# A change to a kernel

A Trainium2 kernel in raw Bass. Each change is traced through the code before it is run; then its result is given, and at the end why.

## The inputs

From the reference program:

~~~python
kernel_name = 'mk_decoder_postln_d1_seqx_r8_56c187'
~~~

The reference program's inputs, by name, type and shape:

~~~text
x: float32 [16, 128, 128]
ctx_1024: float32 [16, 128, 128]
L0_attn_W_Q: float32 [16, 64, 128]
L0_attn_b_Q: float32 [16, 64]
L0_attn_W_K: float32 [16, 64, 128]
L0_attn_b_K: float32 [16, 64]
L0_attn_W_V: float32 [16, 64, 128]
L0_attn_b_V: float32 [16, 64]
L0_attn_W_O: float32 [16, 128, 64]
L0_attn_b_O: float32 [128]
L0_xattn_Wq: float32 [1024, 128]
L0_xattn_bq: float32 [1024]
L0_xattn_Wk: float32 [1024, 128]
L0_xattn_bk: float32 [1024]
L0_xattn_Wv: float32 [1024, 128]
L0_xattn_bv: float32 [1024]
L0_xattn_Wo: float32 [128, 1024]
L0_xattn_bo: float32 [128]
L0_ffn_routing_token: float32 [128]
L0_ffn_light_gamma: float32 [128]
L0_ffn_light_w1: float32 [128, 64]
L0_ffn_light_b1: float32 [64]
L0_ffn_light_w2: float32 [64, 128]
L0_ffn_light_b2: float32 [128]
L0_ffn_heavy_gamma: float32 [128]
L0_ffn_heavy_w1: float32 [128, 512]
L0_ffn_heavy_b1: float32 [512]
L0_ffn_heavy_w2: float32 [512, 128]
L0_ffn_heavy_b2: float32 [128]
~~~

## The kernel

This version passes the check below. Parts that the changes do not touch are left out, as marked.

~~~python
from contextlib import ExitStack
import concourse.bass as bass
from concourse import mybir
B, T, D = 16, 128, 128
H, DH = 16, 64
HD = H * DH
NC = HD // 128
HALF = T // 2
IH, J, K = 2, 4, 8
FH, FL = 512, 64
NF = FH // 128 + 1
GB = 4
BANK = 512
EPS = 1e-5
NG = B // GB
def build(nc, x_nat, x_t, ctx_t, w_qk, w_v, w_o, b_qk, b_v, b_o,
          w2_q, w2_k, w2_v, w2_o, b2_q, b2_k, b2_v, b2_o,
          w_up, g_light, g_heavy, w_down, w_down_light, b_up, bd_light, bd_heavy,
          ident_in, perm_in, mask_in, out):
    fp32 = mybir.dt.float32
    fp32r = mybir.dt.float32r
    ALU = mybir.AluOpType
    ACT = mybir.ActivationFunctionType
    AX = mybir.AxisListType
    ctx = ExitStack()
    with ctx:
        def sb(name, shape, dtype=fp32):
            return ctx.enter_context(nc.sbuf_tensor(name, shape, dtype))
        def sem(name):
            return ctx.enter_context(nc.semaphore(name))
# ... lines 31 to 36 left out
        wo2 = sb("wo2", [128, K * D])
# ... lines 38 to 48 left out
        bdl_row = sb("bdl_row", [128, D])
        bdh_row = sb("bdh_row", [128, D])
        gam = sb("gam", [128, 2])
        ident = sb("ident", [128, 128])
        perm = sb("perm", [128, 128])
        mask = sb("mask", [128, K])
        minus_half = sb("minus_half", [128, 4])
        eps = sb("eps", [128, 4])
        xg, xg_hi, xg_lo = sb("xg", [128, GB * T]), sb("xg_hi", [128, GB * T], fp32r), sb("xg_lo", [128, GB * T], fp32r)
        cg, cg_hi, cg_lo = sb("cg", [128, GB * T]), sb("cg_hi", [128, GB * T], fp32r), sb("cg_lo", [128, GB * T], fp32r)
        xres = [sb(f"xres{i}", [T, D]) for i in range(2)]
        qt = sb("qt", [128, NC * GB * T])
        kt = sb("kt", [128, NC * GB * T])
# ... lines 62 to 66 left out
        pt = sb("pt", [T, H * T])
        ot = sb("ot", [128, NC * T])
        t1 = sb("t1", [T, D])
        st1 = sb("st1", [T, 6])
        mv1 = sb("mv1", [T, 2])
        ve1 = sb("ve1", [T, 1])
        rs1 = sb("rs1", [T, 1])
        x1 = sb("x1", [T, D])
        x1b = [sb(f"x1b{i}", [T, D]) for i in range(2)]
        x1t = sb("x1t", [128, T])
        qb = sb("qb", [128, HALF * 2 * H])
        kt2 = sb("kt2", [128, GB * H * HALF])
        v2s = sb("v2s", [T, HD])
        v2 = sb("v2", [128, J * 2 * IH * DH])
        s2 = sb("s2", [128, IH * K * H])
        mx2 = sb("mx2", [128, IH * K])
        sum2 = sb("sum2", [128, IH * K])
        inv2 = sb("inv2", [128, IH * K])
        pb = sb("pb", [128, IH * J * 2 * K * H])
        ot2 = sb("ot2", [128, K * H * 8])
        t2 = sb("t2", [T, D])
        st2 = sb("st2", [T, 6])
        mv2 = sb("mv2", [T, 2])
        ve2 = sb("ve2", [T, 1])
        rs2 = sb("rs2", [T, 1])
        x2 = sb("x2", [T, D])
        sq = sb("sq", [T, D])
        ss = sb("ss", [T, 1])
        ssm = sb("ssm", [T, 1])
        rn = sb("rn", [T, 1])
        xn = sb("xn", [T, D])
        x2b = sb("x2b", [T, B * D])
        xnt = sb("xnt", [128, B * T])
        ht = [qt[:, c * GB * T:(c + 1) * GB * T] for c in range(NF)]
        t3 = sb("t3", [T, GB * D])
        st3 = sb("st3", [T, GB * 6])
        mv3 = sb("mv3", [T, GB * 2])
        ve3 = sb("ve3", [T, GB])
        rs3 = sb("rs3", [T, GB])
        wqk, wv, wk2, wv2 = pb, pt, ot2, v2
        ps = ctx.enter_context(nc.psum_tensor("ps", [128, 8 * BANK], fp32))
        def bank(n, cols=BANK, banks=1):
            return ps[:, n * BANK:n * BANK + (banks - 1) * BANK + cols]
        T_BANK = [7, 0, 1, 6]
        V_BANK = [7, 0]
        PV_BANK = [1, 6]
        S_BANK = [7, 0, 1, 6]
        V2, O, PT2, X1T, PV2, Q2, O2, S2 = [2, 3], 4, 5, 2, [3, 4], [5, 2], 3, 4
        BLOCK_BANKS = {"A": [3, 4, 5, 2], "B": [2, 3, 4, 5], "C": [2, 3, 4, 5], "D": [2, 3, 4, 5],
                       "E": [2, 3, 4, 5], "F": [2, 3, 4, 5]}
        def dve_count(group, blk, r):
            return 8 * group + 2 * "ABCD".index(blk) + r + 1
        def k2_dve_count(group, blk, r):
            return 4 * group + 2 * "EF".index(blk) + r + 1
        def k2_act_count(group, blk, r):
            return 4 * group + 2 * "EF".index(blk) + r - 1
        def k2_half(c, h2, pp, kt2, src):
            return (kt2[64 * pp:64 * pp + 64, :].rearrange("p (b g t) -> p b g t", b=GB, g=H)[:, :, 2 * c + h2, :],
                    src.rearrange("p (b e t) -> p b e t", b=GB, e=2)[64 * h2:64 * h2 + 64, :, pp, :])
        def ot2_half(ih):
            return (ot2[:].rearrange("p (k h e) -> p k h e", k=K, h=H)[:, :, :, ih * J:(ih + 1) * J].rearrange("p k h j -> p j k h"),
                    bank(PV2[ih]).rearrange("p (j k h) -> p j k h", j=J, k=K))
        def act_count(group, blk, r):
            return 8 * group + 2 * "ABCD".index(blk) + r - 1
        H_BANK, X2T_BANK, Y_BANK = [0, 1], 6, 7
        in_xres = [sem(f"in_xres{i}") for i in range(2)]
# ... lines 133 to 140 left out
        in_perm = sem("in_perm")
        in_wk2 = sem("in_wk2")
        in_wq2 = sem("in_wq2")
        in_bqk2 = sem("in_bqk2")
        in_wv2 = sem("in_wv2")
        in_bv2 = sem("in_bv2")
        in_mask = sem("in_mask")
        in_wo2 = sem("in_wo2")
        in_bo2 = sem("in_bo2")
        in_ffn = sem("in_ffn")
        v2_moved = sem("v2_moved")
        out_stored = sem("out_stored")
        x_hi, x_lo, c_hi, c_lo, w_hi, w_lo = (sem(n) for n in ("x_hi", "x_lo", "c_hi", "c_lo", "w_hi", "w_lo"))
# ... lines 154 to 163 left out
        q2_ready, v2s_ready, s2_ready = (sem(n) for n in ("q2_ready", "v2s_ready", "s2_ready"))
        mx2_ready, sub2_ready, exp2_ready, sum2_ready, inv2_ready, p2_ready = (
            sem(n) for n in ("mx2_ready", "sub2_ready", "exp2_ready", "sum2_ready", "inv2_ready", "p2_ready"))
        pb_ready, ot2_by_act, ot2_by_dve = sem("pb_ready"), sem("ot2_by_act"), sem("ot2_by_dve")
        sum2x_ready, stats2_ready, mv2_ready, ve2_ready, rs2_ready = (
            sem(n) for n in ("sum2x_ready", "stats2_ready", "mv2_ready", "ve2_ready", "rs2_ready"))
        x2_ready, ss_ready, ssm_ready, rn_ready, xn_ready, xnt_ready, x2b_ready = (
            sem(n) for n in ("x2_ready", "ss_ready", "ssm_ready", "rn_ready", "xn_ready", "xnt_ready", "x2b_ready"))
        zeroed, half_set, bq_scaled, wup_scaled, bd_summed = (sem(n) for n in ("zeroed", "half_set", "bq_scaled", "wup_scaled", "bd_summed"))
        ht_ready, y_read, stats3_ready, mv3_ready, ve3_ready, rs3_ready, out_ready = (
            sem(n) for n in ("ht_ready", "y_read", "stats3_ready", "mv3_ready", "ve3_ready", "rs3_ready", "out_ready"))
        block = ctx.enter_context(nc.Block())
        FIRST_LOOPED, LAST_LOOPED, LAST = 3, 14, B + 1
        def run_steps(eng, step):
            for s in range(FIRST_LOOPED):
                step(s, s // 2, s // GB, s % GB, s < B, 1 <= s <= B, s >= 2)
            with eng.Fori(0, (LAST_LOOPED + 1 - FIRST_LOOPED) // GB) as i:
                for n in range(FIRST_LOOPED, FIRST_LOOPED + GB):
                    step(GB * i + n, GB // 2 * i + n // 2, i + n // GB, n % GB, True, True, True)
            for s in range(LAST_LOOPED + 1, LAST):
                step(s, s // 2, s // GB, s % GB, s < B, 1 <= s <= B, s >= 2)
        SPLITS = ([(wqk, wqk_hi, wqk_lo, u, in_wqk[u]) for u in range(4)] + [(wv, wv_hi, wv_lo, u, in_wv) for u in range(2)] +
# ... lines 186 to 188 left out
        def _(sp):
            sp.dma_start(xg[:], x_t[0]).then_inc(in_xg, 16)
            for u in range(4):
                sp.dma_start(wqk[:, u * BANK:(u + 1) * BANK], w_qk[:, u * BANK:(u + 1) * BANK]).then_inc(in_wqk[u], 16)
            sp.dma_start(wv[:, 0:HD], w_v).then_inc(in_wv, 16)
            sp.dma_start(cg[:], ctx_t[0]).then_inc(in_cg, 16)
            for tile, src, s_in in ((wk2[:], w2_k, in_wk2), (bk2[:], b2_k, in_bqk2), (bq2[:], b2_q, in_bqk2),
                                    (ident[:], ident_in, in_ident), (wv2[:], w2_v, in_wv2), (bv[:], b_v, in_bv),
                                    (wo[:], w_o, in_wo), (perm[:], perm_in, in_perm), (wq2[:], w2_q, in_wq2),
                                    (xres[1][:], x_nat[1], in_xres[1]), (mask[:], mask_in, in_mask), (wo2[:], w2_o, in_wo2)):
                sp.dma_start(tile, src).then_inc(s_in, 16)
            def step(s, h, g, phase, a, bc, d):
                b_par = 1 - phase % 2
                if phase == 3 and not isinstance(s, int):
                    sp.wait_ge(x_lo, g + 1)
                    sp.dma_start(xg[:], x_t[bass.ds(g + 1, 1)].rearrange("g p t -> p (g t)")).then_inc(in_xg, 16)
                    sp.wait_ge(c_lo, g + 1)
                    sp.dma_start(cg[:], ctx_t[bass.ds(g + 1, 1)].rearrange("g p t -> p (g t)")).then_inc(in_cg, 16)
                if a and bc and not (isinstance(s, int) and s == B - 1):
                    sp.wait_ge(sum1_ready, s)
                    sp.dma_start(xres[b_par][:], x_nat[bass.ds(s + 1, 1)].rearrange("b p t -> p (b t)")).then_inc(in_xres[b_par], 16)
                if bc:
                    if d:
                        sp.wait_ge(mm_pv2, 2 * s - 2)
                    else:
                        sp.wait_ge(v2s_ready, 2 * s)
                    for j in range(J):
                        for pp in range(2):
                            for ih in range(IH):
                                first = pp * HALF + ih * K * J + j
                                col = ((j * 2 + pp) * IH + ih) * DH
                                sp.dma_start(v2[:, col:col + DH],
                                             v2s[first:first + (K - 1) * J + 1:J, :].rearrange("k (g d) -> k g d", g=H)
                                             ).then_inc(v2_moved, 16)
            run_steps(sp, step)
            with sp.Fori(0, B // GB) as g:
                sp.wait_ge(out_ready, g + 1)
                sp.dma_start(out[bass.ds(g * GB, GB)].rearrange("b t d -> t b d"),
                             x2b[:, bass.ds(g * (GB * D), GB * D)].rearrange("t (b d) -> t b d", b=GB)
                             ).then_inc(out_stored, 16)
            sp.wait_ge(out_stored, 16 * (B // GB))
        @block.gpsimd
        def _(pool):
            nc.gpsimd.memset(minus_half[:], -0.5).then_inc(half_set, 1)
            nc.gpsimd.memset(eps[:], EPS).then_inc(half_set, 1)
            nc.gpsimd.memset(qb[:], 0.0).then_inc(zeroed, 1)
            pool.dma_start(bo_row[:], b_o.partition_broadcast(128)).then_inc(in_bo, 16)
            pool.dma_start(bo2_row[:], b2_o.partition_broadcast(128)).then_inc(in_bo2, 16)
            pool.dma_start(bv2_row[:], b2_v.partition_broadcast(128)).then_inc(in_bv2, 16)
            for tile, src in ((bdl_row[:], bd_light.partition_broadcast(128)), (bdh_row[:], bd_heavy.partition_broadcast(128)),
                              (gam[:, 0:1], g_light), (gam[:, 1:2], g_heavy), (wup[:], w_up),
                              (wdn[:], w_down), (wdl[:], w_down_light), (bup[:], b_up)):
                pool.dma_start(tile, src).then_inc(in_ffn, 16)
            pool.wait_ge(in_bo, 16)
            pool.wait_ge(in_ffn, 8 * 16)
            nc.gpsimd.tensor_tensor(bdl_row[:], bdl_row[:], bdh_row[:], ALU.add).then_inc(bd_summed, 1)
            pool.wait_ge(bd_summed, 1)
            pool.wait_ge(half_set, 2)
            pool.wait_ge(in_bo2, 16)
            s2v = s2[:].rearrange("p (i g) -> p i g", g=H)
            def softmax2(s):
                pool.wait_ge(mx2_ready, s - 1)
                nc.gpsimd.tensor_tensor(s2v, s2v, mx2[:].unsqueeze(2).to_broadcast([128, IH * K, H]),
                                        ALU.subtract).then_inc(sub2_ready, 1)
                pool.wait_ge(inv2_ready, s - 1)
                nc.gpsimd.tensor_tensor(s2v, s2v, inv2[:].unsqueeze(2).to_broadcast([128, IH * K, H]),
                                        ALU.mult).then_inc(p2_ready, 1)
            def rstd2(s):
                pool.wait_ge(mv2_ready, s - 1)
                nc.gpsimd.tensor_tensor(ve2[:], mv2[:, 1:2], eps[:, 0:1], ALU.add).then_inc(ve2_ready, 1)
                pool.wait_ge(ve2_ready, s - 1)
                nc.gpsimd.tensor_tensor(rs2[:], ve2[:], minus_half[:, 0:1], ALU.pow).then_inc(rs2_ready, 1)
            def rms2(s):
                pool.wait_ge(ssm_ready, s - 1)
                nc.gpsimd.tensor_tensor(rn[:], ssm[:], minus_half[:, 0:1], ALU.pow).then_inc(rn_ready, 1)
                nc.gpsimd.tensor_tensor(x2b[:, bass.ds((s - 2) * D, D)], x2[:], bdl_row[:], ALU.add).then_inc(x2b_ready, 1)
            def step(s, h, g, phase, a, bc, d):
                par, b_par = phase % 2, 1 - phase % 2
                if a:
                    pool.wait_ge(in_xres[par], 16 * (h + 1))
                    nc.gpsimd.tensor_tensor(xres[par][:], xres[par][:], bo_row[:], ALU.add).then_inc(xres_ready, 1)
                if d:
                    softmax2(s)
                if bc:
                    pool.wait_ge(mv1_ready, s)
                    nc.gpsimd.tensor_tensor(ve1[:], mv1[:, 1:2], eps[:, 0:1], ALU.add).then_inc(ve1_ready, 1)
                    pool.wait_ge(ve1_ready, s)
                    nc.gpsimd.tensor_tensor(rs1[:], ve1[:], minus_half[:, 0:1], ALU.pow).then_inc(rs1_ready, 1)
                    pool.wait_ge(x1_ready, s)
                    nc.gpsimd.tensor_tensor(x1b[b_par][:], x1[:], bo2_row[:], ALU.add).then_inc(x1b_ready, 1)
                for half in range(2):
                    if a:
                        pool.wait_ge(inv_ready, 2 * s + half + 1)
                        ph = p[:, half * 8 * T:(half + 1) * 8 * T].rearrange("q (h k) -> q h k", h=8)
                        nc.gpsimd.tensor_tensor(ph, ph, row_inv[:, 8 * half:8 * half + 8].unsqueeze(2).to_broadcast([T, 8, T]),
                                                ALU.mult).then_inc(p_ready, 1)
                if d:
                    rstd2(s)
                    rms2(s)
# ... lines 288 to 299 left out
        def _(act):
            act.dma_start(bqk[:], b_qk).then_inc(in_bqk, 16)
            act.dma_start(xres[0][:], x_nat[0]).then_inc(in_xres[0], 16)
            def split_hi(n):
                tile, hi, _, u, loaded = SPLITS[n]
                act.wait_ge(loaded, 16)
                nc.scalar.activation(hi[:, u * BANK:(u + 1) * BANK], tile[:, u * BANK:(u + 1) * BANK], ACT.Copy).then_inc(w_hi, 1)
            def x_high(group):
                act.wait_ge(in_xg, 16 * group + 16)
                nc.scalar.activation(xg_hi[:], xg[:], ACT.Copy).then_inc(x_hi, 1)
            def c_high(group):
                act.wait_ge(in_cg, 16 * group + 16)
                nc.scalar.activation(cg_hi[:], cg[:], ACT.Copy).then_inc(c_hi, 1)
            def qk_out(group, blk):
                for r in (2, 3):
                    u = 4 * "ABCD".index(blk) + r
                    dst = (qt if u < NC else kt)[:, (u % NC) * GB * T:(u % NC + 1) * GB * T]
                    act.wait_ge(mm_qk, 16 * group + u + 1)
                    nc.scalar.activation(dst, bank(BLOCK_BANKS[blk][r]), ACT.Identity, bias=bqk[:, u:u + 1],
                                         scale=DH ** -0.5 if u < NC else 1.0).then_inc(qk_by_act, 1)
            def k2_out(group, blk):
                for r in (2, 3):
                    c = 4 * "EF".index(blk) + r
                    act.wait_ge(mm_k2, 8 * group + c + 1)
                    for h2 in range(2):
                        for pp in range(2):
                            dst, src = k2_half(c, h2, pp, kt2, bank(BLOCK_BANKS[blk][r]))
                            last = nc.scalar.activation(dst, src, ACT.Identity, bias=bk2[64 * h2:64 * h2 + 64, c:c + 1])
                    last.then_inc(k2_by_act, 1)
            def exp2(s):
                act.wait_ge(sub2_ready, s - 1)
                nc.scalar.activation(s2[:], s2[:], ACT.Exp, scale=DH ** -0.5).then_inc(exp2_ready, 1)
            def regrouped(s):
                act.wait_ge(mm_pv2, 2 * (s - 2) + 1)
                dst, src = ot2_half(0)
                nc.scalar.activation(dst, src, ACT.Copy).then_inc(ot2_by_act, 1)
            def normed_x2(s):
                act.wait_ge(rn_ready, s - 1)
                nc.scalar.activation(xn[:], x2[:], ACT.Copy, scale=rn[:, 0:1]).then_inc(xn_ready, 1)
            def x2_transposed(s, where):
                act.wait_ge(mm_x2t, s - 1)
                nc.scalar.activation(xnt[:, bass.ds((s - 2) * T, T)], bank(where, T), ACT.Copy).then_inc(xnt_ready, 1)
            def step(s, h, g, phase, a, bc, d):
                par, b_par = phase % 2, 1 - phase % 2
                def transposed(u):
                    act.wait_ge(mm_t, 4 * s - 4 + u + 1)
                    nc.scalar.activation(pt[:, u * BANK:(u + 1) * BANK], bank(T_BANK[u]), ACT.Copy).then_inc(pt_ready, 1)
                def exponentials(q):
                    act.wait_ge(max_ready, 4 * s + q + 1)
                    for pos in range(4):
                        hd = 8 * (q // 2) + 2 * pos + q % 2
                        last = nc.scalar.activation(p[:, hd * T:(hd + 1) * T], bank(S_BANK[q])[:, pos * T:(pos + 1) * T], ACT.Exp,
                                                    bias=neg_max[:, hd:hd + 1], accum_out=row_sum[:, hd:hd + 1])
                    last.then_inc(exp_ready, 1)
# ... lines 354 to 400 left out
                if phase == 3 and not static:
                    act.wait_ge(mm_v, 2 * s + 2)
                    x_high(g + 1)
                if d:
# ... lines 405 to 412 left out
                    split_hi(9)
                if phase == 3 and not static:
                    qk_out(g + 1, "B")
                if phase == 0 and a:
                    if static and s == 0:
                        act.wait_ge(in_bqk2, 32)
                    k2_out(g, "E")
            run_steps(act, step)
            act.wait_ge(in_ffn, 8 * 16)
            for g in range(B // GB):
                for c in range(NF):
                    if (g, c) == (0, 0):
                        exp2(LAST)
# ... lines 426 to 434 left out
                    m = 128 if c < NF - 1 else FL
                    act.wait_ge(mm_h, NF * g + c + 1)
                    nc.scalar.activation(ht[c][0:m, :], bank(H_BANK[(NF * g + c) % 2])[0:m, :], ACT.Gelu,
                                         bias=bup[0:m, c:c + 1]).then_inc(ht_ready, 1)
        @block.vector
        def _(dve):
# ... lines 441 to 444 left out
            def split_lo(n):
                tile, hi, lo, u, _ = SPLITS[n]
                cols = slice(u * BANK, (u + 1) * BANK)
                dve.wait_ge(w_hi, n + 1)
                nc.vector.tensor_tensor(lo[:, cols], tile[:, cols], hi[:, cols].bitcast(fp32), ALU.subtract).then_inc(w_lo, 1)
            def x_low(group):
                dve.wait_ge(x_hi, group + 1)
                nc.vector.tensor_tensor(xg_lo[:], xg[:], xg_hi[:].bitcast(fp32), ALU.subtract).then_inc(x_lo, 1)
            def c_low(group):
                dve.wait_ge(c_hi, group + 1)
                nc.vector.tensor_tensor(cg_lo[:], cg[:], cg_hi[:].bitcast(fp32), ALU.subtract).then_inc(c_lo, 1)
            def qk_out(group, blk):
                for r in (0, 1):
                    u = 4 * "ABCD".index(blk) + r
                    dst = (qt if u < NC else kt)[:, (u % NC) * GB * T:(u % NC + 1) * GB * T]
                    dve.wait_ge(mm_qk, 16 * group + u + 1)
                    nc.vector.tensor_scalar(dst, bank(BLOCK_BANKS[blk][r]), DH ** -0.5 if u < NC else 1.0, bqk[:, u:u + 1],
                                            ALU.mult, ALU.add).then_inc(qk_by_dve, 1)
            def k2_out(group, blk):
                for r in (0, 1):
                    c = 4 * "EF".index(blk) + r
                    dve.wait_ge(mm_k2, 8 * group + c + 1)
                    for h2 in range(2):
                        for pp in range(2):
                            dst, src = k2_half(c, h2, pp, kt2, bank(BLOCK_BANKS[blk][r]))
                            last = nc.vector.tensor_scalar(dst, src, bk2[64 * h2:64 * h2 + 64, c:c + 1], None, ALU.add)
                    last.then_inc(k2_by_dve, 1)
            def regrouped(s):
                dve.wait_ge(mm_pv2, 2 * (s - 2) + 2)
                dst, src = ot2_half(1)
                nc.vector.tensor_copy(dst, src).then_inc(ot2_by_dve, 1)
            def max2(s):
                dve.wait_ge(s2_ready, s - 1)
                nc.vector.reduce_max(mx2[:], s2v, AX.X).then_inc(mx2_ready, 1)
            def sums2(s):
                dve.wait_ge(exp2_ready, s - 1)
                nc.vector.reduce_sum(sum2[:], s2v, AX.X).then_inc(sum2_ready, 1)
                dve.wait_ge(sum2_ready, s - 1)
                nc.vector.reciprocal(inv2[:], sum2[:]).then_inc(inv2_ready, 1)
            def block_diagonal(s, ih):
                dve.wait_ge(mm_pt2, s - 1)
                o = pb[:, ih * 1024:(ih + 1) * 1024].rearrange("p (q k h) -> p q k h", q=2 * J, k=K)
                i = bank(PT2)[:, ih * 128:(ih + 1) * 128].rearrange("p (q h) -> p q h", h=H)
                nc.vector.tensor_tensor(o, i.unsqueeze(2).to_broadcast([128, 2 * J, K, H]),
                                        mask[:].unsqueeze(1).unsqueeze(3).to_broadcast([128, 2 * J, K, H]),
                                        ALU.mult).then_inc(pb_ready, 1)
            def stats2(s, par):
                dve.wait_ge(mm_o2, s - 1)
                dve.wait_ge(x1b_ready, s - 1)
                nc.vector.tensor_tensor(t2[:], bank(O2, D), x1b[par][:], ALU.add).then_inc(sum2x_ready, 1)
                dve.wait_ge(sum2x_ready, s - 1)
                nc.vector.bn_stats(st2[:], t2[:]).then_inc(stats2_ready, 1)
                dve.wait_ge(bq_scaled, 1)
                dve.wait_ge(stats2_ready, s - 1)
                nc.vector.bn_aggr(mv2[:], st2[:]).then_inc(mv2_ready, 1)
            def x2_out(s):
                dve.wait_ge(rs2_ready, s - 1)
                nc.vector.tensor_scalar(x2[:], t2[:], mv2[:, 0:1], rs2[:, 0:1], ALU.subtract, ALU.mult).then_inc(x2_ready, 1)
                dve.wait_ge(x2_ready, s - 1)
                nc.vector.tensor_tensor_reduce(out=sq[:], in0=x2[:], in1=x2[:], scale=1.0, scalar=0.0,
                                               op0=ALU.mult, op1=ALU.add, accum_out=ss[:, 0:1]).then_inc(ss_ready, 1)
                dve.wait_ge(ss_ready, s - 1)
                nc.vector.tensor_scalar(ssm[:], ss[:], 1e-24, None, ALU.max).then_inc(ssm_ready, 1)
            def step(s, h, g, phase, a, bc, d):
                par, b_par = phase % 2, 1 - phase % 2
                static = isinstance(s, int)
                def q2_out(u):
                    dve.wait_ge(mm_q2, 2 * s - 2 + u + 1)
                    src = bank(Q2[u]).rearrange("p (c e t) -> p c e t", c=4, e=2)
                    for h2 in range(2):
                        rows = slice(64 * h2, 64 * h2 + 64)
                        for pp in range(2):
                            o = qb[64 * pp:64 * pp + 64, :].rearrange("p (t e h) -> p t e h", e=2, h=H)[:, :, pp, 8 * u + h2:8 * u + 8:2]
                            last = nc.vector.tensor_tensor(o, src[rows, :, pp, :].rearrange("p c t -> p t c"),
                                                           bq2[rows, 4 * u:4 * u + 4].unsqueeze(1).to_broadcast([64, HALF, 4]), ALU.add)
                    last.then_inc(q2_ready, 1)
                def score_max(q):
                    first = 8 * (q // 2) + q % 2
                    dve.wait_ge(mm_s, 4 * s + q + 1)
                    nc.vector.reduce_max(neg_max[:, first:first + 7:2], bank(S_BANK[q]).rearrange("p (h k) -> p h k", h=4),
                                         AX.X, negate=True).then_inc(max_ready, 1)
                if static and s == 0:
                    x_low(0)
# ... lines 528 to 579 left out
                if bc:
                    dve.wait_ge(rs1_ready, s)
                    nc.vector.tensor_scalar(x1[:], t1[:], mv1[:, 0:1], rs1[:, 0:1], ALU.subtract, ALU.mult).then_inc(x1_ready, 1)
                if a:
                    score_max(1)
# ... lines 585 to 589 left out
                if phase == 3 and not static:
                    x_low(g + 1)
                if phase == 0 and a and bc:
                    c_low(g)
                if bc:
                    if static and s == 1:
                        dve.wait_ge(zeroed, 1)
                        dve.wait_ge(in_bqk2, 32)
                    q2_out(0)
                if d:
                    regrouped(s)
                if a:
                    dve.wait_ge(exp_ready, 4 * s + 2)
                    nc.vector.reciprocal(row_inv[:, 0:8], row_sum[:, 0:8]).then_inc(inv_ready, 1)
# ... lines 604 to 610 left out
                if d:
                    stats2(s, par)
                if d:
                    x2_out(s)
                if bc:
                    dve.wait_ge(mm_s2, s)
                    sp2 = bank(S2, BANK, 2).rearrange("p (i g j) -> p i g j", g=H, j=J)
                    for j in range(J):
                        last = nc.vector.tensor_copy(s2[32 * j:32 * j + 32, :].rearrange("p (i g) -> p i g", g=H),
                                                    sp2[32 * j:32 * j + 32, :, :, j])
                    last.then_inc(s2_ready, 1)
                if static and s == 0:
                    split_lo(8)
                    split_lo(9)
                    dve.wait_ge(in_bqk2, 32)
                if phase == 0 and a:
                    k2_out(g, "E")
                if phase == 3 and not static:
                    qk_out(g + 1, "B")
                if static and s == 1:
                    dve.wait_ge(in_ffn, 8 * 16)
                    nc.vector.tensor_scalar(wup[:, 0:FH], wup[:, 0:FH], gam[:, 1:2], D ** 0.5, ALU.mult, ALU.mult).then_inc(wup_scaled, 1)
                    nc.vector.tensor_scalar(wup[:, FH:FH + FL], wup[:, FH:FH + FL], gam[:, 0:1], D ** 0.5, ALU.mult, ALU.mult).then_inc(wup_scaled, 1)
            run_steps(dve, step)
            def norm3(g):
                t3v = t3[:].rearrange("p (b d) -> p b d", b=GB)
                dve.wait_ge(x2b_ready, GB * (g + 1))
                dve.wait_ge(mm_y, g + 1)
                if g:
                    dve.wait_ge(out_ready, g)
                nc.vector.tensor_tensor(t3[:], bank(Y_BANK), x2b[:, g * (GB * D):(g + 1) * (GB * D)], ALU.add).then_inc(y_read, 1)
                dve.wait_ge(y_read, g + 1)
                for bb in range(GB):
                    last = nc.vector.bn_stats(st3[:, 6 * bb:6 * bb + 6], t3v[:, bb, :])
                last.then_inc(stats3_ready, 1)
                dve.wait_ge(stats3_ready, g + 1)
                for bb in range(GB):
                    last = nc.vector.bn_aggr(mv3[:, 2 * bb:2 * bb + 2], st3[:, 6 * bb:6 * bb + 6])
                last.then_inc(mv3_ready, 1)
                dve.wait_ge(rs3_ready, g + 1)
                for bb in range(GB):
                    col = (g * GB + bb) * D
                    last = nc.vector.tensor_scalar(x2b[:, col:col + D], t3v[:, bb, :], mv3[:, 2 * bb:2 * bb + 1],
                                                   rs3[:, bb:bb + 1], ALU.subtract, ALU.mult)
                last.then_inc(out_ready, 1)
# ... lines 656 to 667 left out
        def _(pe):
            def product3(out_cols, w_hi_cols, w_lo_cols, m_hi, m_lo):
                nc.tensor.matmul(out_cols, w_hi_cols, m_hi, start=True, stop=False)
                nc.tensor.matmul(out_cols, w_hi_cols, m_lo, start=False, stop=False)
                return nc.tensor.matmul(out_cols, w_lo_cols, m_hi, start=False, stop=True)
            def project_qk(group, blk, before):
                for r in range(4):
                    u = 4 * "ABCD".index(blk) + r
                    before(r)
                    cols = slice(u * 128, (u + 1) * 128)
                    product3(bank(BLOCK_BANKS[blk][r]), wqk_hi[:, cols], wqk_lo[:, cols], xg_hi[:], xg_lo[:]).then_inc(mm_qk, 1)
            def project_k2(group, blk, before):
                for r in range(4):
                    c = 4 * "EF".index(blk) + r
                    before(r)
                    cols = slice(c * 128, (c + 1) * 128)
                    product3(bank(BLOCK_BANKS[blk][r]), wk2_hi[:, cols], wk2_lo[:, cols], cg_hi[:], cg_lo[:]).then_inc(mm_k2, 1)
            def transpose_p2(s):
                pe.wait_ge(p2_ready, s - 1)
                for ih in range(IH):
                    last = nc.tensor.transpose(bank(PT2)[:, ih * 128:(ih + 1) * 128], s2[:, ih * 128:(ih + 1) * 128], ident[:])
                last.then_inc(mm_pt2, 1)
            def weighted_v2(s, ih):
                pe.wait_ge(pb_ready, 2 * (s - 2) + ih + 1)
                for q in range(2 * J):
                    pp = q % 2
                    last = nc.tensor.matmul(bank(PV2[ih])[64 * pp:64 * pp + 64, (q // 2) * 128:(q // 2 + 1) * 128],
                                            v2[:, (q * IH + ih) * DH:(q * IH + ih + 1) * DH],
                                            pb[:, (ih * 2 * J + q) * 128:(ih * 2 * J + q + 1) * 128], start=True, stop=True)
                last.then_inc(mm_pv2, 1)
            def project_o2(s):
                pe.wait_ge(ot2_by_act, s - 1)
                pe.wait_ge(ot2_by_dve, s - 1)
                for k in range(K):
                    last = nc.tensor.matmul(bank(O2, D), ot2[:, k * 128:(k + 1) * 128], wo2[:, k * D:(k + 1) * D],
                                            start=k == 0, stop=k == K - 1)
                last.then_inc(mm_o2, 1)
            def transpose_x2(s, where):
                pe.wait_ge(xn_ready, s - 1)
                nc.tensor.transpose(bank(where, T), xn[:], ident[:]).then_inc(mm_x2t, 1)
            def step(s, h, g, phase, a, bc, d):
                par, b_par = phase % 2, 1 - phase % 2
                static = isinstance(s, int)
                late = not static or s > 2
                def read(r, before):
                    group, blk = before
                    if r < 2:
                        pe.wait_ge(qk_by_dve, dve_count(group, blk, r))
                    else:
                        pe.wait_ge(qk_by_act, act_count(group, blk, r))
                def read_k2(r, blk):
                    if r < 2:
                        pe.wait_ge(k2_by_dve, k2_dve_count(g, blk, r))
                    else:
                        pe.wait_ge(k2_by_act, k2_act_count(g, blk, r))
                def ring_wait(r):
                    if phase == 0 and a:
                        read(r, (g, "D"))
                    elif phase == 1 and a:
                        read_k2(r, "F")
                    elif r == 1 and late:
                        pe.wait_ge(sum2x_ready, s - 2)
                    elif r == 2:
                        pe.wait_ge(s2_ready, s - 1)
                def transpose_p(u):
                    if u % 2 == 0:
                        pe.wait_ge(p_ready, 2 * s - 2 + u // 2 + 1)
                    for i in range(4):
                        hd = 4 * u + i
                        last = nc.tensor.transpose(bank(T_BANK[u])[:, i * T:(i + 1) * T], p[:, hd * T:(hd + 1) * T], ident[:])
                    last.then_inc(mm_t, 1)
# ... lines 739 to 829 left out
                def project_q2(u):
                    for c in range(4):
                        last = nc.tensor.matmul(bank(Q2[u])[:, c * T:(c + 1) * T],
                                                wq2[:, (4 * u + c) * 128:(4 * u + c + 1) * 128], x1t[:], start=True, stop=True)
                    last.then_inc(mm_q2, 1)
# ... lines 835 to 855 left out
                if d:
                    pe.wait_ge(in_wo2, 16)
                    project_o2(s)
                if phase == 3 and not static:
                    read(1, (g + 1, "A"))
                    read(2, (g + 1, "A"))
                if bc:
                    pe.wait_ge(sum1_ready, s)
                    pe.wait_ge(q2_ready, 2 * s)
                    if phase == 1:
                        read_k2(1, "F")
                        read_k2(3, "F")
                    for i in range(IH * K):
                        last = nc.tensor.matmul(bank(S2, BANK, 2)[:, i * H * J:(i + 1) * H * J],
                                                qb[:, i * 128:(i + 1) * 128],
                                                kt2[:].rearrange("p (b g t) -> p b g t", b=GB, g=H)[:, (phase - 1) % GB, :, J * i:J * i + J], start=True, stop=True)
                    last.then_inc(mm_s2, 1)
                if phase == 3 and not static:
                    def before_b(r):
                        if r == 0:
                            read(3, (g + 1, "A"))
                        elif r == 1:
                            pe.wait_ge(sum2x_ready, s - 1)
                        else:
                            pe.wait_ge(s2_ready, s)
                    project_qk(g + 1, "B", before_b)
                if phase == 0 and a:
# ... lines 883 to 885 left out
                    def before_e(r):
                        if static and s == 0:
                            read(r, (0, "D"))
                        elif r == 1:
                            pe.wait_ge(sum2x_ready, s - 1)
                        elif r >= 2:
                            pe.wait_ge(s2_ready, s)
                    project_k2(g, "E", before_e)
            run_steps(pe, step)
            def up(g, c):
                m = 128 if c < NF - 1 else FL
                nc.tensor.matmul(bank(H_BANK[(NF * g + c) % 2])[0:m, :], wup[:, c * 128:c * 128 + m],
                                 xnt[:, g * (GB * T):(g + 1) * (GB * T)], start=True, stop=True).then_inc(mm_h, 1)
# ... lines 899 to 930 left out
def kernel(x, ctx_1024, L0_attn_W_Q, L0_attn_b_Q, L0_attn_W_K, L0_attn_b_K, L0_attn_W_V, L0_attn_b_V, L0_attn_W_O,
# ... lines 932 to 935 left out
    import concourse.bacc as bacc
    from concourse.bass_utils import run_bass_kernel_spmd
    def a(z):
        return np.ascontiguousarray(np.asarray(z))
    def chunks(z):
        return a(np.asarray(z).reshape(-1, 128).T)
    order = np.arange(T).reshape(IH, J, 2, K).transpose(2, 0, 3, 1).reshape(-1)
    perm = np.zeros((T, T), np.float32)
    perm[order, np.arange(T)] = 1.0
    mask = np.zeros((128, K), np.float32)
    mask[np.arange(128), np.arange(128) // H] = 1.0
    x = np.asarray(x)
    c = np.asarray(ctx_1024)
    b_up = np.zeros((128, NF), np.float32)
    b_up[:, 0:NF - 1] = np.asarray(L0_ffn_heavy_b1).reshape(NF - 1, 128).T
    b_up[0:FL, NF - 1] = np.asarray(L0_ffn_light_b1)
    arrays = {
        "x_nat": a(x),
# ... lines 954 to 974 left out
        "b_up": b_up,
        "bd_light": a(L0_ffn_light_b2),
        "bd_heavy": a(L0_ffn_heavy_b2),
        "ident_in": np.eye(128, dtype=np.float32),
        "perm_in": perm,
        "mask_in": mask,
    }
    nc = bacc.Bacc("TRN2", target_bir_lowering=False, num_devices=1)
    args = {n: nc.dram_tensor(n, z.shape, mybir.dt.from_np(z.dtype), kind="ExternalInput").ap() for n, z in arrays.items()}
    out = nc.dram_tensor("out", (B, T, D), mybir.dt.float32, kind="ExternalOutput").ap()
    build(nc, out=out, **args)
    r = run_bass_kernel_spmd(nc, [arrays], core_ids=[0])
    return r.results[0]["out"]
~~~

## The check

Each version is built for the chip and then run in the instruction-level simulator with its race detector on. The run must end, and the outputs must be finite and agree with the reference within bounds. A version can fail by a data race, a semaphore race, a deadlock, NaN or inf, wrong values, a read of memory that it has not written, or a refusal by the build. The simulator fills memory that was never written with NaN and refuses most reads of bytes that still belong to an earlier tile.

## Change 1, to the kernel above

~~~diff
--- before.py
+++ after.py
@@ -16,7 +16,7 @@
 def build(nc, x_nat, x_t, ctx_t, w_qk, w_v, w_o, b_qk, b_v, b_o,
           w2_q, w2_k, w2_v, w2_o, b2_q, b2_k, b2_v, b2_o,
           w_up, g_light, g_heavy, w_down, w_down_light, b_up, bd_light, bd_heavy,
-          ident_in, perm_in, mask_in, out):
+          ident_in, perm_in, mask_in, own_j_in, out):
     fp32 = mybir.dt.float32
     fp32r = mybir.dt.float32r
     ALU = mybir.AluOpType
@@ -52,6 +52,7 @@
         ident = sb("ident", [128, 128])
         perm = sb("perm", [128, 128])
         mask = sb("mask", [128, K])
+        own_j = sb("own_j", [128, J])
         minus_half = sb("minus_half", [128, 4])
         eps = sb("eps", [128, 4])
         xg, xg_hi, xg_lo = sb("xg", [128, GB * T]), sb("xg_hi", [128, GB * T], fp32r), sb("xg_lo", [128, GB * T], fp32r)
@@ -74,16 +75,16 @@
         x1 = sb("x1", [T, D])
         x1b = [sb(f"x1b{i}", [T, D]) for i in range(2)]
         x1t = sb("x1t", [128, T])
-        qb = sb("qb", [128, HALF * 2 * H])
-        kt2 = sb("kt2", [128, GB * H * HALF])
+        qt2 = sb("qt2", [128, HALF * H])
+        kb = sb("kb", [128, GB * HALF * 2 * H])
         v2s = sb("v2s", [T, HD])
         v2 = sb("v2", [128, J * 2 * IH * DH])
         s2 = sb("s2", [128, IH * K * H])
         mx2 = sb("mx2", [128, IH * K])
         sum2 = sb("sum2", [128, IH * K])
         inv2 = sb("inv2", [128, IH * K])
-        pb = sb("pb", [128, IH * J * 2 * K * H])
-        ot2 = sb("ot2", [128, K * H * 8])
+        pb = pt
+        ot2 = ot
         t2 = sb("t2", [T, D])
         st2 = sb("st2", [T, 6])
         mv2 = sb("mv2", [T, 2])
@@ -98,12 +99,12 @@
         x2b = sb("x2b", [T, B * D])
         xnt = sb("xnt", [128, B * T])
         ht = [qt[:, c * GB * T:(c + 1) * GB * T] for c in range(NF)]
-        t3 = sb("t3", [T, GB * D])
+        t3 = kt[:, 0:GB * D]
         st3 = sb("st3", [T, GB * 6])
         mv3 = sb("mv3", [T, GB * 2])
         ve3 = sb("ve3", [T, GB])
         rs3 = sb("rs3", [T, GB])
-        wqk, wv, wk2, wv2 = pb, pt, ot2, v2
+        wqk, wv, wk2, wv2 = pt, p, ot, v2
         ps = ctx.enter_context(nc.psum_tensor("ps", [128, 8 * BANK], fp32))
         def bank(n, cols=BANK, banks=1):
             return ps[:, n * BANK:n * BANK + (banks - 1) * BANK + cols]
@@ -120,9 +121,9 @@
             return 4 * group + 2 * "EF".index(blk) + r + 1
         def k2_act_count(group, blk, r):
             return 4 * group + 2 * "EF".index(blk) + r - 1
-        def k2_half(c, h2, pp, kt2, src):
-            return (kt2[64 * pp:64 * pp + 64, :].rearrange("p (b g t) -> p b g t", b=GB, g=H)[:, :, 2 * c + h2, :],
-                    src.rearrange("p (b e t) -> p b e t", b=GB, e=2)[64 * h2:64 * h2 + 64, :, pp, :])
+        def k2_half(c, h2, ih, src):
+            return (kb[64 * ih:64 * ih + 64, :].rearrange("p (b t e g) -> p b t e g", b=GB, e=2, g=H)[:, :, :, ih, 2 * c + h2],
+                    src.rearrange("p (b e t) -> p b e t", b=GB, e=2)[64 * h2:64 * h2 + 64, :, ih, :])
         def ot2_half(ih):
             return (ot2[:].rearrange("p (k h e) -> p k h e", k=K, h=H)[:, :, :, ih * J:(ih + 1) * J].rearrange("p k h j -> p j k h"),
                     bank(PV2[ih]).rearrange("p (j k h) -> p j k h", j=J, k=K))
@@ -144,7 +145,7 @@
         in_bqk2 = sem("in_bqk2")
         in_wv2 = sem("in_wv2")
         in_bv2 = sem("in_bv2")
-        in_mask = sem("in_mask")
+        in_mask, in_own_j = sem("in_mask"), sem("in_own_j")
         in_wo2 = sem("in_wo2")
         in_bo2 = sem("in_bo2")
         in_ffn = sem("in_ffn")
@@ -169,7 +170,7 @@
             sem(n) for n in ("sum2x_ready", "stats2_ready", "mv2_ready", "ve2_ready", "rs2_ready"))
         x2_ready, ss_ready, ssm_ready, rn_ready, xn_ready, xnt_ready, x2b_ready = (
             sem(n) for n in ("x2_ready", "ss_ready", "ssm_ready", "rn_ready", "xn_ready", "xnt_ready", "x2b_ready"))
-        zeroed, half_set, bq_scaled, wup_scaled, bd_summed = (sem(n) for n in ("zeroed", "half_set", "bq_scaled", "wup_scaled", "bd_summed"))
+        own_picked, zeroed, half_set, bq_scaled, wup_scaled, bd_summed = (sem(n) for n in ("own_picked", "zeroed", "half_set", "bq_scaled", "wup_scaled", "bd_summed"))
         ht_ready, y_read, stats3_ready, mv3_ready, ve3_ready, rs3_ready, out_ready = (
             sem(n) for n in ("ht_ready", "y_read", "stats3_ready", "mv3_ready", "ve3_ready", "rs3_ready", "out_ready"))
         block = ctx.enter_context(nc.Block())
@@ -195,7 +196,7 @@
             for tile, src, s_in in ((wk2[:], w2_k, in_wk2), (bk2[:], b2_k, in_bqk2), (bq2[:], b2_q, in_bqk2),
                                     (ident[:], ident_in, in_ident), (wv2[:], w2_v, in_wv2), (bv[:], b_v, in_bv),
                                     (wo[:], w_o, in_wo), (perm[:], perm_in, in_perm), (wq2[:], w2_q, in_wq2),
-                                    (xres[1][:], x_nat[1], in_xres[1]), (mask[:], mask_in, in_mask), (wo2[:], w2_o, in_wo2)):
+                                    (xres[1][:], x_nat[1], in_xres[1]), (own_j[:], own_j_in, in_own_j), (mask[:], mask_in, in_mask), (wo2[:], w2_o, in_wo2)):
                 sp.dma_start(tile, src).then_inc(s_in, 16)
             def step(s, h, g, phase, a, bc, d):
                 b_par = 1 - phase % 2
@@ -212,13 +213,13 @@
                         sp.wait_ge(mm_pv2, 2 * s - 2)
                     else:
                         sp.wait_ge(v2s_ready, 2 * s)
-                    for j in range(J):
-                        for pp in range(2):
+                    for pp in range(2):
+                        for j in range(J):
                             for ih in range(IH):
-                                first = pp * HALF + ih * K * J + j
-                                col = ((j * 2 + pp) * IH + ih) * DH
+                                first = (ih * K * 2 + pp) * J + j
+                                col = ((pp * J + j) * IH + ih) * DH
                                 sp.dma_start(v2[:, col:col + DH],
-                                             v2s[first:first + (K - 1) * J + 1:J, :].rearrange("k (g d) -> k g d", g=H)
+                                             v2s[first:first + (K - 1) * 2 * J + 1:2 * J, :].rearrange("k (g d) -> k g d", g=H)
                                              ).then_inc(v2_moved, 16)
             run_steps(sp, step)
             with sp.Fori(0, B // GB) as g:
@@ -231,7 +232,7 @@
         def _(pool):
             nc.gpsimd.memset(minus_half[:], -0.5).then_inc(half_set, 1)
             nc.gpsimd.memset(eps[:], EPS).then_inc(half_set, 1)
-            nc.gpsimd.memset(qb[:], 0.0).then_inc(zeroed, 1)
+            nc.gpsimd.memset(kb[:], 0.0).then_inc(zeroed, 1)
             pool.dma_start(bo_row[:], b_o.partition_broadcast(128)).then_inc(in_bo, 16)
             pool.dma_start(bo2_row[:], b2_o.partition_broadcast(128)).then_inc(in_bo2, 16)
             pool.dma_start(bv2_row[:], b2_v.partition_broadcast(128)).then_inc(in_bv2, 16)
@@ -322,8 +323,8 @@
                     c = 4 * "EF".index(blk) + r
                     act.wait_ge(mm_k2, 8 * group + c + 1)
                     for h2 in range(2):
-                        for pp in range(2):
-                            dst, src = k2_half(c, h2, pp, kt2, bank(BLOCK_BANKS[blk][r]))
+                        for ih in range(IH):
+                            dst, src = k2_half(c, h2, ih, bank(BLOCK_BANKS[blk][r]))
                             last = nc.scalar.activation(dst, src, ACT.Identity, bias=bk2[64 * h2:64 * h2 + 64, c:c + 1])
                     last.then_inc(k2_by_act, 1)
             def exp2(s):
@@ -416,6 +417,7 @@
                 if phase == 0 and a:
                     if static and s == 0:
                         act.wait_ge(in_bqk2, 32)
+                        act.wait_ge(zeroed, 1)
                     k2_out(g, "E")
             run_steps(act, step)
             act.wait_ge(in_ffn, 8 * 16)
@@ -465,8 +467,8 @@
                     c = 4 * "EF".index(blk) + r
                     dve.wait_ge(mm_k2, 8 * group + c + 1)
                     for h2 in range(2):
-                        for pp in range(2):
-                            dst, src = k2_half(c, h2, pp, kt2, bank(BLOCK_BANKS[blk][r]))
+                        for ih in range(IH):
+                            dst, src = k2_half(c, h2, ih, bank(BLOCK_BANKS[blk][r]))
                             last = nc.vector.tensor_scalar(dst, src, bk2[64 * h2:64 * h2 + 64, c:c + 1], None, ALU.add)
                     last.then_inc(k2_by_dve, 1)
             def regrouped(s):
@@ -513,9 +515,9 @@
                     src = bank(Q2[u]).rearrange("p (c e t) -> p c e t", c=4, e=2)
                     for h2 in range(2):
                         rows = slice(64 * h2, 64 * h2 + 64)
-                        for pp in range(2):
-                            o = qb[64 * pp:64 * pp + 64, :].rearrange("p (t e h) -> p t e h", e=2, h=H)[:, :, pp, 8 * u + h2:8 * u + 8:2]
-                            last = nc.vector.tensor_tensor(o, src[rows, :, pp, :].rearrange("p c t -> p t c"),
+                        for ih in range(IH):
+                            o = qt2[64 * ih:64 * ih + 64, :].rearrange("p (t h) -> p t h", h=H)[:, :, 8 * u + h2:8 * u + 8:2]
+                            last = nc.vector.tensor_tensor(o, src[rows, :, ih, :].rearrange("p c t -> p t c"),
                                                            bq2[rows, 4 * u:4 * u + 4].unsqueeze(1).to_broadcast([64, HALF, 4]), ALU.add)
                     last.then_inc(q2_ready, 1)
                 def score_max(q):
@@ -593,8 +595,7 @@
                     c_low(g)
                 if bc:
                     if static and s == 1:
-                        dve.wait_ge(zeroed, 1)
-                        dve.wait_ge(in_bqk2, 32)
+                        dve.wait_ge(in_own_j, 16)
                     q2_out(0)
                 if d:
                     regrouped(s)
@@ -614,15 +615,18 @@
                     x2_out(s)
                 if bc:
                     dve.wait_ge(mm_s2, s)
-                    sp2 = bank(S2, BANK, 2).rearrange("p (i g j) -> p i g j", g=H, j=J)
-                    for j in range(J):
-                        last = nc.vector.tensor_copy(s2[32 * j:32 * j + 32, :].rearrange("p (i g) -> p i g", g=H),
-                                                    sp2[32 * j:32 * j + 32, :, :, j])
-                    last.then_inc(s2_ready, 1)
+                    scores = bank(S2, BANK, 2).rearrange("p (k j n) -> p k j n", k=K, j=J)
+                    own = s2[:].rearrange("p (k n) -> p k n", k=K)
+                    nc.vector.tensor_scalar(own, scores[:, :, 0], own_j[:, 0:1], None, ALU.mult).then_inc(own_picked, 1)
+                    for j in range(1, J):
+                        dve.wait_ge(own_picked, (J - 1) * s - (J - 1) + j)
+                        nc.vector.scalar_tensor_tensor(out=own, in0=scores[:, :, j], scalar=own_j[:, j:j + 1], in1=own,
+                                                       op0=ALU.mult, op1=ALU.add).then_inc(own_picked if j < J - 1 else s2_ready, 1)
                 if static and s == 0:
                     split_lo(8)
                     split_lo(9)
                     dve.wait_ge(in_bqk2, 32)
+                    dve.wait_ge(zeroed, 1)
                 if phase == 0 and a:
                     k2_out(g, "E")
                 if phase == 3 and not static:
@@ -633,12 +637,12 @@
                     nc.vector.tensor_scalar(wup[:, FH:FH + FL], wup[:, FH:FH + FL], gam[:, 0:1], D ** 0.5, ALU.mult, ALU.mult).then_inc(wup_scaled, 1)
             run_steps(dve, step)
             def norm3(g):
-                t3v = t3[:].rearrange("p (b d) -> p b d", b=GB)
+                t3v = t3.rearrange("p (b d) -> p b d", b=GB)
                 dve.wait_ge(x2b_ready, GB * (g + 1))
                 dve.wait_ge(mm_y, g + 1)
                 if g:
                     dve.wait_ge(out_ready, g)
-                nc.vector.tensor_tensor(t3[:], bank(Y_BANK), x2b[:, g * (GB * D):(g + 1) * (GB * D)], ALU.add).then_inc(y_read, 1)
+                nc.vector.tensor_tensor(t3, bank(Y_BANK), x2b[:, g * (GB * D):(g + 1) * (GB * D)], ALU.add).then_inc(y_read, 1)
                 dve.wait_ge(y_read, g + 1)
                 for bb in range(GB):
                     last = nc.vector.bn_stats(st3[:, 6 * bb:6 * bb + 6], t3v[:, bb, :])
@@ -685,13 +689,14 @@
             def transpose_p2(s):
                 pe.wait_ge(p2_ready, s - 1)
                 for ih in range(IH):
-                    last = nc.tensor.transpose(bank(PT2)[:, ih * 128:(ih + 1) * 128], s2[:, ih * 128:(ih + 1) * 128], ident[:])
+                    last = nc.tensor.transpose(bank(PT2)[:, ih * 128:(ih + 1) * 128], s2[:].rearrange("p (k e g) -> p k e g", k=K, e=IH)[:, :, ih, :], ident[:])
                 last.then_inc(mm_pt2, 1)
             def weighted_v2(s, ih):
                 pe.wait_ge(pb_ready, 2 * (s - 2) + ih + 1)
-                for q in range(2 * J):
-                    pp = q % 2
-                    last = nc.tensor.matmul(bank(PV2[ih])[64 * pp:64 * pp + 64, (q // 2) * 128:(q // 2 + 1) * 128],
+                for n in range(2 * J):
+                    j, pp = n // 2, n % 2
+                    q = pp * J + j
+                    last = nc.tensor.matmul(bank(PV2[ih])[64 * pp:64 * pp + 64, j * 128:(j + 1) * 128],
                                             v2[:, (q * IH + ih) * DH:(q * IH + ih + 1) * DH],
                                             pb[:, (ih * 2 * J + q) * 128:(ih * 2 * J + q + 1) * 128], start=True, stop=True)
                 last.then_inc(mm_pv2, 1)
@@ -865,10 +870,11 @@
                     if phase == 1:
                         read_k2(1, "F")
                         read_k2(3, "F")
-                    for i in range(IH * K):
-                        last = nc.tensor.matmul(bank(S2, BANK, 2)[:, i * H * J:(i + 1) * H * J],
-                                                qb[:, i * 128:(i + 1) * 128],
-                                                kt2[:].rearrange("p (b g t) -> p b g t", b=GB, g=H)[:, (phase - 1) % GB, :, J * i:J * i + J], start=True, stop=True)
+                    for i in range(K * 2):
+                        k, pp = i // 2, i % 2
+                        first = ((phase - 1) % GB * K * 2 + i) * 2 * J * H
+                        last = nc.tensor.matmul(bank(S2, BANK, 2)[64 * pp:64 * pp + 64, k * 128:(k + 1) * 128],
+                                                qt2[:, i * J * H:(i + 1) * J * H], kb[:, first:first + 128], start=True, stop=True)
                     last.then_inc(mm_s2, 1)
                 if phase == 3 and not static:
                     def before_b(r):
@@ -939,11 +945,13 @@
         return np.ascontiguousarray(np.asarray(z))
     def chunks(z):
         return a(np.asarray(z).reshape(-1, 128).T)
-    order = np.arange(T).reshape(IH, J, 2, K).transpose(2, 0, 3, 1).reshape(-1)
+    order = np.arange(T).reshape(IH, J, 2, K).transpose(0, 3, 2, 1).reshape(-1)
     perm = np.zeros((T, T), np.float32)
     perm[order, np.arange(T)] = 1.0
     mask = np.zeros((128, K), np.float32)
     mask[np.arange(128), np.arange(128) // H] = 1.0
+    own_j = np.zeros((128, J), np.float32)
+    own_j[np.arange(128), np.arange(128) // H % J] = 1.0
     x = np.asarray(x)
     c = np.asarray(ctx_1024)
     b_up = np.zeros((128, NF), np.float32)
@@ -978,6 +986,7 @@
         "ident_in": np.eye(128, dtype=np.float32),
         "perm_in": perm,
         "mask_in": mask,
+        "own_j_in": own_j,
     }
     nc = bacc.Bacc("TRN2", target_bir_lowering=False, num_devices=1)
     args = {n: nc.dram_tensor(n, z.shape, mybir.dt.from_np(z.dtype), kind="ExternalInput").ap() for n, z in arrays.items()}
~~~

### Trace

1. The diff, hunk by hunk.
 - `build` gains `own_j_in`; new `own_j` [128,4].
 - `qb`, `kt2` become `qt2` [128,1024] and `kb` [128,8192].
 - `pb = pt`, `ot2 = ot`, `t3 = kt[:, 0:512]`; staging becomes `wqk, wv, wk2, wv2 = pt, p, ot, v2`.
 - `k2_half` splits by `ih` and writes `kb`.
 - Semaphores `in_own_j` and `own_picked` are added; SP loads `own_j`; the `v2` gather indices change.
 - The memset goes to `kb`; ACT and DVE wait on `zeroed` before block E.
 - `q2_out` writes `qt2`; DVE's two waits at s = 1 become one on `in_own_j`.
 - The score evacuation from banks 4 and 5 becomes four masked DVE instructions.
 - `norm3` uses `t3` as an access pattern.
 - `transpose_p2`, `weighted_v2` and the score matmuls get new indices; host `order` and `own_j` follow.

2. Sizes. `pt` has H*T = 2048 columns, and `pb` had 2*4*2*8*16 = 2048. `ot` has 8*128 = 1024, as `ot2` had. Staged `wqk` needs four 512-column parts = 2048, and `wk2` needs 1024. `p` is indexed up to 16*128 = 2048, and `wv` uses 1024. Column sum: +3072 for the q/k buffers, +4 for `own_j`, -3584 for the three merged buffers, so the total shrinks by 508 fp32 columns.

3. Host order. The new position of token ih*64 + j*16 + pp*8 + k is n = ih*64 + k*8 + pp*4 + j. The gather takes `first = (ih*K*2 + pp)*J + j` with step 8: at ih=1, pp=1, j=2 the first row is (16+1)*4+2 = 70 = 64+0+4+2, and the last is 70+56 = 126, with slice end 127. This agrees. The array line that applies `order` to an input is left out; only the value of `order` changes for it.

4. q side. In `q2_out`, e is now the upper half of n, so `src[rows, :, ih, :]` gives [64,4,64]. The output is partitions 64*ih, columns t*16+h, heads 8u+h2 to 8u+8 step 2: four heads. All 1024 columns are written over u = 0,1 and both h2, on both partition halves. `qt2` therefore needs no memset.

5. k side. `kb` columns are (b, t, e, g), written only at e = ih on partitions 64*ih. Other cells come from Pool's memset. Who orders memset against the writers? ACT and DVE each run `wait_ge(zeroed, 1)` before their first `k2_out(g, "E")`; F follows on the same queues. Is the dropped DVE `in_bqk2` wait still needed for `bq2` at s = 1? DVE already waited for 32 at s = 0, which covers both loads.

6. Score matmuls. i runs 0..15, k = i//2, pp = i%2. `qt2[:, 64i:64i+64]` holds t = 4i+j = 8k+4pp+j. `first = (b*16+i)*128`; the b stride is 64*32 = 2048 = 16*128. At b=3, i=15, first = 8064 and the end is 8192, in bounds. Output rows start at 64*pp, columns k*128: k=0..3 lie in bank 4 and k=4..7 in bank 5, no matmul crossing. Each has `start=True` and nothing accumulates, so the quadrant-wide clearing of bits in the Trainium skill's PSUM page does no harm. All 128 partitions by 1024 columns are written before `mm_s2`.

7. Evacuation. Row p = 64pp+16j+h wants column block j' = j; `own_j[p, p//16 % 4] = 1` picks it. Zero times a finite score adds zero. The PSUM page allows one tensor input from PSUM per VectorE instruction: `in0` is PSUM, `in1` is SBUF, the scalar is a [128,1] column. Both shapes are [128,8,32].

8. Its counts. Three increments of `own_picked` per step: tensor_scalar, j=1, j=2. The waits are 3s-3+j. At s=1: 1, 2, 3. At s=2: 4, 5, 6. At s=16: 46, 47, 48. Each equals all increments issued before it, so each in-place read follows the preceding write's completion. The last instruction raises `s2_ready` once per step, as before; since j=3 waited for j=2, that count covers every bank read.

9. `own_j` readiness: DVE waits `in_own_j` 16 at s = 1, before the first `own_picked`, and one DMA gives 16. The DMA sits in SP's initial list with no wait in front of it.

10. Probabilities. `s2` is now (k, ih, g); `s2v` still groups 16 contiguous g. The transpose takes `[:, :, ih, :]`, [128,8,16], giving rows k*16+g and columns pp*64+j*16+h. `block_diagonal` reads q = pp*J+j, and `mask` selects p//16 = k. `v2` is gathered at q = pp*J+j with partitions (k,g). `weighted_v2` writes rows 64*pp, columns j*128, exactly what `ot2_half` reads. Is a three-dimensional transpose input legal? All steps stay inside a partition row and 8*16 = 128, so the hardware form fits; a builder shape check remains a small risk.

11. Reuse of `qt2` and `kb`. `q2_out` for s waits `mm_q2`, issued after the previous step's scores; the skill says matmuls complete in program order. At phase 0 the scores of b=3 precede `project_k2(g, "E")`, and writers wait `mm_k2`. At phase 1 the scores wait on F counts, which include E's.

12. `pb = pt`. Does the next attention copy overwrite `pb` early? `transposed(u)` waits `mm_t` of transposes that PE issues after the prior step's `weighted_v2`, so no. Does `block_diagonal` overwrite `pt` before this step's attention product has read it? It waits `mm_pt2`; that closes it if the product precedes `transpose_p2` on PE, whose call lies in the left-out part of step.

13. `ot2 = ot`. `regrouped` waits `mm_pv2`, and the next `ot` writes follow PE work after `project_o2`. Bank 4 is both `O` and `PV2[1]`, and DVE's `regrouped` stands after `x1`, so the output projection is finished for that half. ACT's half waits only for `weighted_v2(s, 0)`; its place relative to the output projection is left out.

14. Staging. `wv` in `p`: `exponentials(0)` and `exponentials(1)` at s = 0 overwrite columns 0..1023. They wait `max_ready` from DVE, so splits 4 and 5 are covered if DVE issues them before `score_max(0)`; those lines are left out. `wqk` in `pt` and `wk2` in `ot` are first overwritten at s = 1, after the s = 0 projections that need the splits.

15. `t3` in `kt`. The last readers are the s = 15 scores; `norm3` waits `mm_y`, later PE work. `ht` uses only `qt`.

16. Weighing. Indices, counts and operands close. No printed line shows a fault; the unprinted PE and DVE order decides the aliases in steps 12 to 14. The riskiest new access is `block_diagonal` writing `pt`, held by `dve.wait_ge(mm_pt2, s - 1)` through PE order. A pass is forecast, with a data race as the main alternative.

Verdict before the run: it passes the check (chance of passing: 69 in 100).

### Result

The version was refused by the build.

~~~text
AssertionError: matmul: the stationary operand (lhsT) lowers to [[256, 128], [32, 8], [1, 16]], which must be a [K, M] pattern with exactly one free dimension (got 3 dims including the partition dim); slice or rearrange lhsT so its free dims merge (the compiler back end: "RHS AP can only have one free dimension")
  line 900, in _: run_steps(pe, step)
  line 180, in run_steps: step(s, s // 2, s // GB, s % GB, s < B, 1 <= s <= B, s >= 2)
  line 812, in step: transpose_p2(s)
  line 692, in transpose_p2: last = nc.tensor.transpose(bank(PT2)[:, ih * 128:(ih + 1) * 128], s2[:].rearrange("p (k e g) -> p k e g", k=K, e=IH)[:, :, ih, :], ident[:])
~~~

## Trying a fix

The message refuses the `in_` operand of `nc.tensor.transpose` in `transpose_p2`, which is the stationary operand. Its pattern has partition step 256 and count 128, then [32, 8] for `k` and [1, 16] for `g`. Change 1 stores `s2` as (k, ih, g) through `own`, so the slice at one `ih` takes 16 columns out of every 32. The step 32 differs from the run 16, the two free dimensions cannot merge, and only one is allowed. Step 10 of the trace judged this form to fit. A repair can leave each `ih` as 128 adjacent columns ordered (k, g). Writing `s2` as (ih, k, g) during the evacuation supplies that without an extra copy. The grouping by 16 `g` in `s2v` is kept. The printed `qt2` stationary slices are already contiguous.

~~~diff
--- before.py
+++ after.py
@@ -616,11 +616,15 @@
                 if bc:
                     dve.wait_ge(mm_s2, s)
-                    scores = bank(S2, BANK, 2).rearrange("p (k j n) -> p k j n", k=K, j=J)
-                    own = s2[:].rearrange("p (k n) -> p k n", k=K)
-                    nc.vector.tensor_scalar(own, scores[:, :, 0], own_j[:, 0:1], None, ALU.mult).then_inc(own_picked, 1)
+                    scores = bank(S2, BANK, 2).rearrange("p (k j e g) -> p k j e g", k=K, j=J, e=IH)
+                    own = s2[:].rearrange("p (e k g) -> p e k g", e=IH, k=K)
+                    for ih in range(IH):
+                        last = nc.vector.tensor_scalar(own[:, ih], scores[:, :, 0, ih], own_j[:, 0:1], None, ALU.mult)
+                    last.then_inc(own_picked, 1)
                     for j in range(1, J):
                         dve.wait_ge(own_picked, (J - 1) * s - (J - 1) + j)
-                        nc.vector.scalar_tensor_tensor(out=own, in0=scores[:, :, j], scalar=own_j[:, j:j + 1], in1=own,
-                                                       op0=ALU.mult, op1=ALU.add).then_inc(own_picked if j < J - 1 else s2_ready, 1)
+                        for ih in range(IH):
+                            last = nc.vector.scalar_tensor_tensor(out=own[:, ih], in0=scores[:, :, j, ih], scalar=own_j[:, j:j + 1],
+                                                                  in1=own[:, ih], op0=ALU.mult, op1=ALU.add)
+                        last.then_inc(own_picked if j < J - 1 else s2_ready, 1)
                 if static and s == 0:
                     split_lo(8)
@@ -690,5 +694,5 @@
                 pe.wait_ge(p2_ready, s - 1)
                 for ih in range(IH):
-                    last = nc.tensor.transpose(bank(PT2)[:, ih * 128:(ih + 1) * 128], s2[:].rearrange("p (k e g) -> p k e g", k=K, e=IH)[:, :, ih, :], ident[:])
+                    last = nc.tensor.transpose(bank(PT2)[:, ih * 128:(ih + 1) * 128], s2[:, ih * 128:(ih + 1) * 128], ident[:])
                 last.then_inc(mm_pt2, 1)
             def weighted_v2(s, ih):
~~~

Each transpose now reads 128 adjacent columns, and its rows remain k*16+g. Every evacuation operand is [128, 8, 16]. Only the second of each pair raises the semaphore, as in `k2_out`, so `own_picked` still rises three times a step and the waits keep their counts. No space is added. The remaining risk is a fault that the refusal hid: a race through the merged buffers `pt`, `ot` and `p`, whose ordering partly lies in left-out lines. A pass is more likely than not. Chance of passing: 74 in 100.

The patched version passed the check.

The run confirms that the build accepts the contiguous slices and that the check passes; the patched version was not run on a chip. The patch cures the fault. It gives up the single evacuation instruction per `j`: eight per step replace four. "Every evacuation operand is [128, 8, 16]" leaves out the `own_j` scalars, which are [128, 1].

## Why change 1 failed

The deciding rule, one free dimension for the stationary operand, comes from the build's message. The Trainium skill's TensorE page gives a transpose as `out = in.T @ identity`, which makes the transposed tile the stationary side. Before the change, `ih` was the outermost index of `s2`, so each slice was one contiguous run; that layout protected the transpose.

On a chip. The build refuses this version, so no program exists and nothing reaches a chip.

The trace in hindsight. Step 10 reached the right operand and closed it wrongly: "All steps stay inside a partition row and 8*16 = 128, so the hardware form fits; a builder shape check remains a small risk." It counted elements and partition membership. It did not lower the pattern, or ask which matmul operand a transpose input becomes.

The printed code held the warning: the printed matmuls and transposes of the earlier kernel take contiguous column slices as stationary operand, while the two-dimensional `kt2` slice stood on the moving side.

The recounts of steps 2, 4, 6 and 8 hold. Step 16's claims "operands close" and "No printed line shows a fault" fall with step 10. The data race named as the alternative rested on the aliases `pb = pt`, `ot2 = ot` and the staging; the patched version keeps them and met no race in the simulator.

To carry over. When a layout change alters the slice that a matmul takes as its stationary operand, lower it to [step, count] pairs and check that the free dimensions merge into one. The input of a TensorE transpose is such an operand. A correct element count does not show it.
